# A change to a kernel

A Trainium2 kernel in raw Bass. Each change is traced through the code before it is run; then its result is given, and at the end why.

## The inputs

From the reference program:

~~~python
kernel_name = 'mk_seq_postln_d1_jaxref_r4_fd86f1'
_drawn_inputs = setup_inputs
def setup_inputs(seed: int=0):
    np.random.seed(seed)
    _w = jnp.asarray
    def _L0_attn_setup():
        import math
        import jax, jax.numpy as jnp
        import numpy as np
        N_HEADS = 16
        D_EMBED = 256
        key = jax.random.key(seed)
        ks = jax.random.split(key, 5)
        b, l, d = (2, 512, D_EMBED)
        return {'x': jax.random.normal(ks[0], (b, l, d), dtype=jnp.float32), 'w_in': jax.random.normal(ks[1], (3 * d, d), dtype=jnp.float32) * 0.02, 'b_in': jax.random.normal(ks[2], (3 * d,), dtype=jnp.float32) * 0.02, 'w_out': jax.random.normal(ks[3], (d, d), dtype=jnp.float32) * 0.02, 'b_out': jax.random.normal(ks[4], (d,), dtype=jnp.float32) * 0.02}
    _L0_attn_in = _L0_attn_setup()
    def _L0_ffn_setup():
        import jax, jax.numpy as jnp
        import numpy as np
        N_HEAD = 16
        N_ACTIVE = 4
        D_MODEL = 256
        D_ATTN = 64
        B = 4
        S = 512
        key = jax.random.key(seed)
        ks = jax.random.split(key, 6)
        sc = 1.0 / np.sqrt(D_MODEL).astype(np.float32)
        return {'x': jax.random.normal(ks[0], (B, S, D_MODEL), jnp.float32), 'Wq': jax.random.normal(ks[1], (D_MODEL, N_HEAD * D_ATTN), jnp.float32) * sc, 'bq': jnp.zeros((N_HEAD * D_ATTN,), jnp.float32), 'Wk': jax.random.normal(ks[2], (D_MODEL, N_HEAD * D_ATTN), jnp.float32) * sc, 'bk': jnp.zeros((N_HEAD * D_ATTN,), jnp.float32), 'Wv': jax.random.normal(ks[3], (D_MODEL, N_HEAD * D_ATTN), jnp.float32) * sc, 'bv': jnp.zeros((N_HEAD * D_ATTN,), jnp.float32), 'Wr': jax.random.normal(ks[4], (D_MODEL, N_HEAD), jnp.float32) * sc, 'br': jnp.zeros((N_HEAD,), jnp.float32), 'Wo': jax.random.normal(ks[5], (N_ACTIVE * D_ATTN, D_MODEL), jnp.float32) * (1.0 / np.sqrt(N_ACTIVE * D_ATTN).astype(np.float32)), 'bo': jnp.zeros((D_MODEL,), jnp.float32)}
    _L0_ffn_in = _L0_ffn_setup()
    _d = {'L0_attn_x': _L0_attn_in['x'], 'L0_attn_w_in': _L0_attn_in['w_in'], 'L0_attn_b_in': _L0_attn_in['b_in'], 'L0_attn_w_out': _L0_attn_in['w_out'], 'L0_attn_b_out': _L0_attn_in['b_out'], 'L0_ffn_Wq': _L0_ffn_in['Wq'], 'L0_ffn_bq': _L0_ffn_in['bq'], 'L0_ffn_Wk': _L0_ffn_in['Wk'], 'L0_ffn_bk': _L0_ffn_in['bk'], 'L0_ffn_Wv': _L0_ffn_in['Wv'], 'L0_ffn_bv': _L0_ffn_in['bv'], 'L0_ffn_Wr': _L0_ffn_in['Wr'], 'L0_ffn_br': _L0_ffn_in['br'], 'L0_ffn_Wo': _L0_ffn_in['Wo'], 'L0_ffn_bo': _L0_ffn_in['bo']}
    _x0 = _d['L0_attn_x']
    _d['L0_attn_x'] = jax.random.normal(jax.random.fold_in(jax.random.key(seed), 1), (4, 2048, 256), dtype=_x0.dtype)
    del _x0
    return _d
def setup_inputs(seed=0):
    import zlib
    import numpy as np
    out = dict(_drawn_inputs(seed))
    spreads = {'L0_ffn_bq': (0.0, 0.8),
     'L0_ffn_bk': (0.0, 0.8),
     'L0_ffn_bv': (0.0, 0.1),
     'L0_ffn_br': (0.0, 0.1),
     'L0_ffn_bo': (0.0, 0.1)}
    factors = {'L0_attn_b_in': 5.613}
    for name, (base, spread) in spreads.items():
        noise = np.random.default_rng([zlib.crc32(name.encode()), seed]).standard_normal(out[name].shape)
        drawn = base * np.exp(spread * noise) if base else spread * noise
        out[name] = jnp.asarray(drawn.astype(out[name].dtype))
    for name, factor in factors.items():
        out[name] = (out[name] * factor).astype(out[name].dtype)
    return out
~~~

## The kernel

This version passes the check below. Parts that the changes do not touch are left out, as marked.

~~~python
import concourse.bass as bass
from concourse import mybir
from contextlib import ExitStack
F32 = mybir.dt.float32
BF16 = mybir.dt.bfloat16
U32 = mybir.dt.uint32
I32 = mybir.dt.int32
ALU = mybir.AluOpType
ACT = mybir.ActivationFunctionType
AX = mybir.AxisListType
ds = bass.ds
P = 128
B, L, D = 4, 2048, 256
NT = L // P
KC = D // P
CH = 512
NCH = L // CH
TPC = CH // P
AH, AD = 16, D // 16
GH = P // AD
FH, FD = 4, 64
NR = 16
# ... lines 23 to 30 left out
A_SLOTS = 4
UNITS = 4
CREDIT = A_SLOTS
def schedule(mode):
# ... lines 35 to 39 left out
    if mode == "AF":
        for u in units:
            A = lambda *i: [("A", u, n) for n in i]
            proj = u % UNITS == 0
            F, T = [("F", u, 0), ("F", u, 1)], [("T", u, 0), ("T", u, 1)]
# ... lines 45 to 50 left out
    F = lambda u: [("F", u, 0), ("F", u, 1)] * (u < 2 * UNITS)
    T = lambda u: [("T", u, 0), ("T", u, 1)]
    P = lambda u, i: [("P", u, i)] * (u % UNITS == 0)
# ... lines 54 to 65 left out
def build(nc, x, w_in, b_in, w_out, b_out, wq, bq, wk, bk, wv, bv, wr, br, wo, bo, out):
    ctx = ExitStack()
    with ctx:
        sb = lambda name, shape, dt=F32: ctx.enter_context(nc.sbuf_tensor(name, shape, dt))
        sem = lambda name: ctx.enter_context(nc.semaphore(name))
        ctx.enter_context(nc.allow_non_contiguous_dma(reason="bias columns"))
        x1_dram = nc.dram_tensor("x1_rows", [NT, P, D], F32).ap()
        ident = sb("ident", [P, P])
        w_inT = sb("w_inT", [P, KC, 3 * D])
        w_outT = sb("w_outT", [P, KC, D])
        wo_sb = sb("wo_sb", [P, KC, D])
        wr_sb = sb("wr_sb", [P, KC, NR])
        b_in_rows = sb("b_in_rows", [P, 3 * D])
        b_out_rows = sb("b_out_rows", [P, D])
        bo_rows = sb("bo_rows", [P, D])
        br_row = sb("br_row", [1, NR])
        qk_bias = sb("qk_bias", [P, 4])
        wv_sel = sb("wv_sel", [P, KC, FH * FD])
        bv_sel = sb("bv_sel", [P, FH * FD])
        wqk_sel = sb("wqk_sel", [P, KC, 2, 2 * FD])
        bqk_sel = sb("bqk_sel", [P, 2])
# ... lines 87 to 94 stand in the diff
        shared = sb("shared", [P, 2 * L])
        probs = shared[:, 0:L]
        probsT = shared[:, L:2 * L].rearrange("p (f k) -> p f k", f=HALF)
        y = shared[:, :].rearrange("p (t d) -> p t d", t=NT)
        qk32 = shared[:, 0:L].rearrange("p (s n) -> p s n", s=4)
# ... lines 100 to 112 stand in the diff
        nmax = sb("nmax", [P, HALF, NT, AH])
        esum = sb("esum", [P, HALF, NT, AH])
        att = sb("att", [P, NT, AH])
# ... lines 116 to 118 left out
        mv = sb("mv", [P, NT, 2])
# ... lines 120 to 124 left out
        xsum = sb("xsum", [P, KC])
        route = sb("route", [1, 4 * NR])
        top_i = sb("top_i", [1, 8], U32)
        head_i = sb("head_i", [1, 8], I32)
        ps = ctx.enter_context(nc.psum_tensor("ps", [P, 8, CH], F32))
        O_BANK, FP_BANK = 6, 7
        bank = lambda n: ps[:, n, :]
        bank_rows = lambda n: ps[:, n, :].rearrange("p (t d) -> p t d", d=D)
        const_in = sem("const_in")
        const_made = sem("const_made")
# ... lines 135 to 140 stand in the diff
        q32_ready = sem("q32_ready")
        k32_ready = sem("k32_ready")
        q_split = sem("q_split")
        k_split = sem("k_split")
        stack_in = [sem("stack_in_even"), sem("stack_in_odd")]
        filled = sem("filled")
        min_ready = sem("min_ready")
        fmin_ready = sem("fmin_ready")
        tile_read = sem("tile_read")
        pv_done = sem("pv_done")
        o_rec = sem("o_rec")
        o_read = sem("o_read")
        comb = sem("comb")
        comb_e = sem("comb_e")
        v_ready = sem("v_ready")
        v_read = sem("v_read")
        o1_ready = sem("o1_ready")
        o1_tr = sem("o1_tr")
        o1T_ready = sem("o1T_ready")
        res_in = sem("res_in")
        res_ready = sem("res_ready")
        yp_ready = sem("yp_ready")
        y_ready = sem("y_ready")
# ... lines 164 to 166 left out
        n_ready = sem("n_ready")
        n_out = sem("n_out")
        x1_tr = sem("x1_tr")
        x1T_ready = sem("x1T_ready")
        rt = sem("rt")
        rt_mm = sem("rt_mm")
        rt_e = sem("rt_e")
        wv_in = sem("wv_in")
        fv_ready = sem("fv_ready")
        fv_read = sem("fv_read")
        fpw_in = sem("fpw_in")
# ... lines 178 to 184 stand in the diff
        LN_STEPS, BN_STEPS = 6, 3
        COMB_STEPS = 6
        ROUTE_STEPS = 11
        N_CONST = 8
        HEAD_DMAS = 12
        SEL_DMAS = 8
        PROJ = (FH + 1) * NCH
# ... lines 192 to 209 left out
        PA, PAF, PF = Phase("A"), Phase("AF"), Phase("F")
        def filled_before(b):
            return 0 if b is None else BODIES * (PA.tiles + PAF.tiles * b)
        def mins_before(b):
            return 0 if b is None else BODIES * (len(PA.mins) + len(PAF.mins) * b)
        def flat(ap):
            return ap.rearrange("p a n -> p (a n)")
# ... lines 217 to 224 left out
        def _(sp):
# ... lines 226 to 229 left out
            sp.dma_start(wr_sb[:, :, :], wr.rearrange("(c p) n -> p c n", p=P)).then_inc(const_in, 16)
            sp.dma_start(b_in_rows[:, :], b_in.partition_broadcast(P)).then_inc(const_in, 16)
            sp.dma_start(b_out_rows[:, :], b_out.partition_broadcast(P)).then_inc(const_in, 16)
            sp.dma_start(bo_rows[:, :], bo.partition_broadcast(P)).then_inc(const_in, 16)
# ... lines 234 to 245 stand in the diff
                    sp.wait_ge(k_split, (b + 1) * NCH * K_STEPS)
                    for r in range(GH):
                        sp.wait_ge(filled, before + (hh * (GH - 1) * tiles if r == 0 else (hh * GH + r - 1) * tiles))
                        for side, levels in ((0, Q_LEVEL), (1, K_LEVEL)):
                            for g, lv in enumerate(levels):
                                sp.dma_start(stack[g * AD:(g + 1) * AD, r % 2, side, :],
                                             flat(split[r * AD:(r + 1) * AD, side, ds(hh, 1), lv, :])
# ... lines 253 to 270 stand in the diff
                    sp.dma_start(wv_sel[:, :, ds(h * FD, FD)],
                                 wv[:, ds(i * FD, FD)].rearrange("(c p) n -> p c n", p=P)).then_inc(wv_in, 16)
                    sp.dma_start(bv_sel[:, ds(h * FD, FD)],
                                 bv[ds(i * FD, FD)].partition_broadcast(P)).then_inc(wv_in, 16)
                def load_head(hh):
                    done = (b * PROJ + hh * NCH) * 2
# ... lines 277 to 279 left out
                    for s, (w, bias) in enumerate(((wq, bq), (wk, bk))):
                        for twice in range(2):
                            sp.dma_start(wqk_sel[:, :, s, twice * FD:(twice + 1) * FD],
                                         w[:, ds(i * FD, FD)].rearrange("(c p) n -> p c n", p=P)).then_inc(fpw_in, 16)
                            sp.dma_start(bqk_sel[twice * FD:(twice + 1) * FD, s:s + 1],
                                         bias[ds(i * FD, FD)].rearrange("(p a) -> p a", a=1)).then_inc(fpw_in, 16)
                with sp.Fori(0, 1 if phase is PAF else FH + 1) as hh:
# ... lines 287 to 303 stand in the diff
        def _(pool):
            pool.memset(ident[:, :], 0.0).then_inc(const_made, 1)
            pool.memset(one[:, :], 1.0).then_inc(const_made, 1)
            pool.memset(vals[:, :, :, FD:FD + 1], 1.0).then_inc(const_made, 1)
# ... lines 308 to 336 stand in the diff
                        H = P // 2
                        low, high, every = (0, H), (H, P), (0, P)
                        q_to = lambda i, r: flat(fq[r[0]:r[1], ds(par, 1), i, ds(c * CH, CH)])
# ... lines 340 to 363 left out
                        pool.drain()
                        pool.tensor_copy(k_to(0, high), kr(high)).then_inc(fsp, 1)
                        pool.drain()
# ... lines 367 to 378 stand in the diff
        def _(pe):
            pe.wait_ge(const_made, 4)
            pe.wait_ge(const_in, 16 * N_CONST)
# ... lines 382 to 390 left out
            pe.wait_ge(wT_read, 1)
            for s in range(4):
                last = pe.matmul(ps[:, 6, s:s + 1], buf_c[0:1, s * P:(s + 1) * P], one[:, :],
# ... lines 394 to 433 stand in the diff
                start = filled_before(b) + CREDIT + it * phase.tiles
                if phase is not PF:
# ... lines 436 to 489 left out
            queries_keys(0, ())
            with pe.Fori(0, FH) as h:
# ... lines 492 to 520 stand in the diff
                    pe.wait_ge(k32_ready, (b + 2) * NCH * 2)
# ... lines 522 to 563 stand in the diff
                mins = mins_before(b) + it * len(phase.mins)
                for tile in phase.act:
                    kind, u, n = tile
                    par, jj = u // UNITS, u % UNITS
                    src = ring(phase.slot[tile])
                    if kind == "A":
                        act.wait_ge(min_ready, mins + phase.min_no[tile])
                        where = (slice(None), n % HALF, TPC * jj + n // HALF, ds(it * 2 + par, 1))
                        act.activation(src, src, ACT.Exp, bias=nmax[where], scale=-1.0,
                                       accum_out=esum[where]).then_inc(tile_read, 1)
                    elif kind == "F":
                        if n == 0:
                            act.wait_ge(min_ready, mins + phase.min_no["F", u, 1])
                        act.activation(probs[:, n * TILE:(n + 1) * TILE], src, ACT.Exp,
                                       bias=fnmax[:, :], scale=-1.0).then_inc(tile_read, 1)
# ... lines 579 to 586 left out
            def step(b, phase):
                act.wait_ge(comb, b * COMB_STEPS + 2)
                act.activation(stats32[:, 1:3, :], stats32[:, 1:3, :], ACT.Exp).then_inc(comb_e, 1)
# ... lines 590 to 625 stand in the diff
        def _(dve):
            v_b_in = b_in_rows[:, :].rearrange("p (h c i) -> p c h i", h=AH, c=3)
            dve.wait_ge(const_in, 16 * N_CONST)
# ... lines 629 to 644 left out
            def queries(b, free, used):
                with dve.Fori(0, NCH) as c:
                    k = b * NCH + c
                    level = lambda lv: split[:, 0, :, lv, ds(c * CH, CH)]
                    queries, rest = qk32[:, 0:2, :], rest32[:, 0:2, :]
                    for what, count in free:
                        dve.wait_ge(what, count)
                    dve.wait_ge(filled, used)
                    dve.wait_ge(qk_ready, k * 4 + 2)
                    dve.wait_ge(q_split, k * Q_STEPS)
                    for s in range(2):
                        last = dve.tensor_scalar(qk32[:, s, :], bank(2 + s), qk_bias[:, s:s + 1],
                                                 -float(AD) ** -0.5, ALU.add, ALU.mult)
                    last.then_inc(q32_ready, 1)
                    dve.wait_ge(q32_ready, k + 1)
                    dve.tensor_copy(level(0), queries).then_inc(q_split, 1)
                    dve.wait_ge(q_split, k * Q_STEPS + 1)
                    dve.tensor_tensor(rest, queries, level(0), ALU.subtract).then_inc(q_split, 1)
                    dve.wait_ge(q_split, k * Q_STEPS + 2)
                    dve.tensor_copy(level(1), rest).then_inc(q_split, 1)
                    dve.wait_ge(q_split, k * Q_STEPS + 3)
                    dve.tensor_tensor(level(2), rest, level(1), ALU.subtract).then_inc(q_split, 1)
# ... lines 667 to 707 left out
            def step(b, phase):
                n = NT * AH
                lows = nmax[:, :, :, :].rearrange("p f t a -> p f (t a)")
# ... lines 711 to 717 stand in the diff
                                  ALU.subtract).then_inc(comb, 1)
                dve.wait_ge(comb_e, b + 1)
                dve.tensor_tensor(stats32[:, 1:3, :], stats32[:, 1:3, :], sums, ALU.mult).then_inc(comb, 1)
# ... lines 721 to 723 left out
                dve.reciprocal(stats32[:, 4, :], stats32[:, 3, :]).then_inc(comb, 1)
                dve.wait_ge(comb, base + 5)
# ... lines 726 to 737 stand in the diff
                        last = dve.bn_stats(st[:, t, :], flat(y[:, ds(c * TPC + t, 1), :]))
                    last.then_inc(bn_ready, 1)
                    dve.drain()
                    for t in range(TPC):
                        last = dve.bn_aggr(mv_chunk[:, t, :], st[:, t, :])
                    last.then_inc(bn_ready, 1)
                    dve.wait_ge(bn_ready, k * BN_STEPS + 2)
                    dve.tensor_copy(mv[:, ds(c * TPC, TPC), :], mv_chunk[:, :, :]).then_inc(bn_ready, 1)
                    dve.wait_ge(bn_ready, k * BN_STEPS + 3)
                def norm_factors(n):
# ... lines 748 to 755 left out
                    dve.wait_ge(ln, base + 4)
                    dve.tensor_scalar(newt[:, :], newt[:, :], -0.5, 1.5, ALU.mult, ALU.add).then_inc(ln, 1)
# ... lines 758 to 790 stand in the diff
                                                      route[:, 49:50], route[:, 50:51], route[:, 52:60])
# ... lines 792 to 798 stand in the diff
                dve.wait_ge(rt_e, b + 1)
                dve.reciprocal(rec, total).then_inc(rt, 1)
                dve.wait_ge(rt, base + 4)
# ... lines 802 to 810 left out
                dve.tensor_scalar(order[:, 0:FH], order[:, 0:FH], -1.0, None, ALU.mult).then_inc(rt, 1)
                dve.drain()
                dve.max(back, order).then_inc(rt, 1)
# ... lines 814 to 820 stand in the diff
                        dve.wait_ge(wv_in, (b + 1) * 2 * FH * 16)
                        dve.wait_ge(fv_ready, b * NCH + c + 1)
                        for t in range(TPC):
                            last = dve.tensor_tensor(
                                vals[:, ds(c * TPC + t, 1), :, 0:FD].rearrange("p a h n -> p (a h) n"),
                                ps[:, 2 + 2 * half + t // 2, (t % 2) * D:(t % 2 + 1) * D].rearrange("p (h n) -> p h n", h=FH),
# ... lines 827 to 835 stand in the diff
                    k_to = lambda i: fk[:, 0, i, ds(c * CH, CH)]
# ... lines 837 to 857 left out
                    dve.tensor_copy(k_to(0)[H:P], fmid[H:P, :]).then_inc(fsp, 1)
                    dve.drain()
# ... lines 860 to 871 stand in the diff
                                         ("Wq", "bq", "Wk", "bk", "Wv", "bv", "Wr", "br", "Wo", "bo")]
# ... lines 873 to 883 left out
    out = nc.dram_tensor("out_rows", (B, L, D), _mybir.dt.float32, kind="ExternalOutput").ap()
# ... lines 885 to 887 left out
~~~

## The check

Each version is built for the chip and then run in the instruction-level simulator with its race detector on. The run must end, and the outputs must be finite and agree with the reference within bounds. A version can fail by a data race, a semaphore race, a deadlock, NaN or inf, wrong values, a read of memory that it has not written, or a refusal by the build. The simulator fills memory that was never written with NaN and refuses most reads of bytes that still belong to an earlier tile. The race detector takes semaphore waits and drains, with what follows from them, as order. Queue order serves between TensorE's matmuls and transposes, except in the row-tile case below; on another engine it does not order a compute instruction's write after an earlier compute instruction's read, whatever the distance. It also counts as data races, when nothing orders them, two engines on one PSUM bank and 32-partition quadrant, reads included; two matmuls from different row tiles of one tiling mode into one bank and quadrant; and two Pool instructions in which different Q7 cores both read or both write the same 16 partitions, the cores being counted from each operand's start partition. A wait on an engine's compute instruction covers its earlier compute instructions. Most reads of SBUF or PSUM bytes last written under another tensor's name are refused, padding included.

## Change 1, to the kernel above

~~~diff
--- before.py
+++ after.py
@@ -87,8 +87,13 @@
         one = sb("one", [1, 1])
         split = sb("split", [P, 2, 2, LV, L], BF16)
         stack = sb("stack", [P, 2, 2, L], BF16)
-        fq = sb("fq", [P, 2, 3, L], BF16)
-        fk = sb("fk", [P, 2, 2, L], BF16)
+        fq_mem = sb("fq_mem", [P, 3 * L])
+        fq = fq_mem[:, :].bitcast(BF16).rearrange("p (a s l) -> p a s l", a=2, s=3)
+        fk_mem = sb("fk_mem", [P, 2 * L])
+        fk = fk_mem[:, :].bitcast(BF16).rearrange("p (a s l) -> p a s l", a=2, s=2)
+        rows_q = fq_mem[:, 0:NT * D].rearrange("p (t d) -> p t d", t=NT)
+        rows_k = fk_mem[:, :].rearrange("p (t d) -> p t d", t=NT)
+        stats32 = fq_mem[:, NT * D:NT * D + 6 * NT * AH].rearrange("p (s n) -> p s n", s=6)
         vals = sb("vals", [P, NT, FH, FD + 1])
         x1T = sb("x1T", [P, KC, L])
         fo = sb("fo", [P, NT, FH * FD])
@@ -100,13 +105,11 @@
         rest32 = shared[:, L:2 * L].rearrange("p (s n) -> p s n", s=4)
         w_rows = shared[:, 0:6 * D].rearrange("p (t d) -> p t d", t=6)
         w_out_rows = shared[:, 6 * D:8 * D].rearrange("p (t d) -> p t d", t=KC)
-        stats32 = shared[:, 0:6 * NT * AH].rearrange("p (s n) -> p s n", s=6)
         buf_a = sb("buf_a", [P, TPC * D])
         buf_b = sb("buf_b", [P, TPC * D])
         buf_c = sb("buf_c", [P, TPC * D])
-        rows_in = buf_a[:, :].rearrange("p (t d) -> p t d", t=TPC)
-        chunkT = buf_b[:, :].rearrange("p (c n) -> p c n", c=KC)
-        rows_mid = buf_c[:, :].rearrange("p (t d) -> p t d", t=TPC)
+        xT = [b[:, :].rearrange("p (c n) -> p c n", c=KC) for b in (buf_a, buf_b)]
+        oT = buf_c[:, :].rearrange("p (c n) -> p c n", c=KC)
         f32s = buf_a[:, :].rearrange("p (s n) -> p s n", s=2)
         frest = buf_b[:, :].rearrange("p (s n) -> p s n", s=2)
         fmid = buf_c[:, 0:CH // 2].bitcast(BF16)
@@ -135,6 +138,7 @@
         wT_ready = sem("wT_ready")
         wT_read = sem("wT_read")
         x_in = sem("x_in")
+        mid_in = sem("mid_in")
         x_tr = sem("x_tr")
         xT_ready = sem("xT_ready")
         qk_ready = sem("qk_ready")
@@ -178,7 +182,6 @@
         fp_ready = sem("fp_ready")
         fp_read = sem("fp_read")
         fsp = sem("fsp")
-        fo_stage = sem("fo_stage")
         N_BODY = 2 * UNITS
         BODIES = FH * 2
         Q_STEPS = K_STEPS = 4
@@ -234,12 +237,12 @@
             sp.dma_start(br_row[:, :], row(br)).then_inc(const_in, 16)
             x_rows = x.rearrange("b (t p) d -> (b t) p d", p=P)
             out_tiles = out.rearrange("b (t p) d -> (b t) p d", p=P)
-            def load_x(b, phase, after=True):
+            def load_rows(dst, src, done, free):
                 with sp.Fori(0, NCH) as c:
-                    sp.wait_ge(y_ready, b * 2 * NCH + c if phase else (b * 2 - 1) * NCH if after else 0)
-                    sp.wait_ge(x_tr, (b * 2 * NCH + phase * NCH + c) * TPC)
-                    sp.dma_start(rows_in, x_rows[ds((b * NCH + c) * TPC, TPC), :, :].rearrange("t p d -> p t d")
-                                 ).then_inc(x_in, 16)
+                    for what, count in free:
+                        sp.wait_ge(what, count)
+                    sp.dma_start(dst[:, ds(c * TPC, TPC), :], src(c).rearrange("t p d -> p t d")).then_inc(done, 16)
+            x_chunk = lambda b: lambda c: x_rows[ds((b * NCH + c) * TPC, TPC), :, :]
             def stack_heads(b, before, tiles, load_head=None):
                 with sp.Fori(0, 2) as hh:
                     sp.wait_ge(q_split, (b + 1) * NCH * Q_STEPS)
@@ -253,18 +256,17 @@
                                              ).then_inc(stack_in[r % 2], 16)
                         if load_head and r % UNITS == 0:
                             load_head(hh * 2 + r // UNITS + 1)
-            load_x(0, 0, False)
+            load_rows(rows_k, x_chunk(0), x_in, ())
+            load_rows(rows_q, x_chunk(0), mid_in, ())
             stack_heads(0, 0, PA.tiles // 2)
             def step(b, phase):
-                load_x(b, 1)
+                if phase is PAF:
+                    load_rows(rows_k, x_chunk(b + 1), x_in,
+                              ((y_ready, b * 2 * NCH), (x_tr, (b * 2 + 1) * NCH)))
                 with sp.Fori(0, NCH) as c:
-                    k = b * 2 * NCH + c
-                    sp.wait_ge(n_out, k * 16)
-                    sp.wait_ge(n_ready, (k + 1) * TPC)
-                    sp.dma_start(x1_dram[ds((c + 1) * TPC - TPC, TPC), :, :].rearrange("t p d -> p t d"),
-                                 rows_mid).then_inc(n_out, 16)
-                if phase is PAF:
-                    load_x(b + 1, 0)
+                    sp.wait_ge(n_ready, (b * 2 * NCH + c + 1) * TPC)
+                    sp.dma_start(x1_dram[ds(c * TPC, TPC), :, :].rearrange("t p d -> p t d"),
+                                 y[:, ds(c * TPC, TPC), :]).then_inc(n_out, 16)
                 with sp.Fori(0, FH) as h:
                     sp.wait_ge(rt, (b + 1) * ROUTE_STEPS)
                     i = sp.value_load(head_i[0:1, ds(h % FH, 1)], min_val=0, max_val=NR - 1)
@@ -287,17 +289,15 @@
                     load_head(hh)
                 if phase is PAF:
                     stack_heads(b + 1, filled_before(b), PAF.tiles // 2, load_head)
+                scored = filled_before(b) + BODIES * phase.tiles
+                load_rows(rows_k, lambda c: x1_dram[ds(c * TPC, TPC), :, :], res_in,
+                          ((filled, scored), (n_out, (b * 2 + 1) * NCH * 16)))
+                if phase is PAF:
+                    load_rows(rows_q, x_chunk(b + 1), mid_in, ((filled, scored),))
                 with sp.Fori(0, NCH) as c:
-                    sp.wait_ge(fsp, (b + 1) * PROJ)
-                    sp.wait_ge(y_ready, (b * 2 + 1) * NCH + c)
-                    sp.dma_start(rows_in, x1_dram[ds(c * TPC, TPC), :, :].rearrange("t p d -> p t d")
-                                 ).then_inc(res_in, 16)
-                with sp.Fori(0, NCH) as c:
-                    k = (b * 2 + 1) * NCH + c
-                    sp.wait_ge(n_out, k * 16)
-                    sp.wait_ge(n_ready, (k + 1) * TPC)
+                    sp.wait_ge(n_ready, ((b * 2 + 1) * NCH + c + 1) * TPC)
                     sp.dma_start(out_tiles[ds((b * NCH + c) * TPC, TPC), :, :].rearrange("t p d -> p t d"),
-                                 rows_mid).then_inc(n_out, 16)
+                                 y[:, ds(c * TPC, TPC), :]).then_inc(n_out, 16)
             next_batches(sp, step)
             sp.wait_ge(n_out, B * 2 * NCH * 16)
         @block.gpsimd
@@ -308,29 +308,24 @@
             pool.wait_ge(const_made, 3)
             pool.affine_select(out=ident[:, :], in_=ident[:, :], compare_op=ALU.not_equal, fill=1.0, base=0,
                                pattern=[[-1, P]], channel_multiplier=1).then_inc(const_made, 1)
-            def split_keys(b, used):
+            def split_keys(b):
                 with pool.Fori(0, NCH) as c:
-                    pool.wait_ge(const_in, 16 * N_CONST)
-                    pool.wait_ge(filled, used)
                     k = b * NCH + c
                     level = lambda lv: split[:, 1, :, lv, ds(c * CH, CH)]
                     keys, rest = qk32[:, 2:4, :], rest32[:, 2:4, :]
-                    pool.wait_ge(k32_ready, k * 2 + 2)
-                    pool.tensor_copy(level(0), keys).then_inc(k_split, 1)
-                    pool.drain()
+                    pool.wait_ge(k_split, k * K_STEPS + 1)
                     pool.tensor_tensor(rest, keys, level(0), ALU.subtract).then_inc(k_split, 1)
-                    pool.drain()
-                    pool.tensor_copy(level(1), rest).then_inc(k_split, 1)
-                    pool.drain()
+                    pool.wait_ge(k_split, k * K_STEPS + 3)
                     pool.tensor_tensor(level(2), rest, level(1), ALU.subtract).then_inc(k_split, 1)
-            split_keys(0, 0)
+            split_keys(0)
             def step(b, phase):
                 with pool.Fori(0, NCH) as c:
-                    pool.wait_ge(x_tr, (b * 2 * NCH + NCH + c + 1) * TPC)
-                    pool.tensor_tensor(rows_in, rows_in, b_out_rows[:, :].unsqueeze(1).to_broadcast([P, TPC, D]),
+                    pool.wait_ge(x_tr, (b * 2 + 1) * NCH + c + 1)
+                    rows = rows_q[:, ds(c * TPC, TPC), :]
+                    pool.tensor_tensor(rows, rows, b_out_rows[:, :].unsqueeze(1).to_broadcast([P, TPC, D]),
                                        ALU.add).then_inc(res_ready, 1)
                 if phase is PAF:
-                    split_keys(b + 1, filled_before(b))
+                    split_keys(b + 1)
                 def split_head(hh, par):
                     with pool.Fori(0, NCH) as c:
                         k = b * PROJ + hh * NCH + c
@@ -367,12 +362,9 @@
                 with pool.Fori(0, FH) as h:
                     split_head(h + 1, (h + 1) % 2)
                 with pool.Fori(0, NCH) as c:
-                    pool.wait_ge(o_read, (b + 1) * FH * NT)
-                    k = (b * 2 + 1) * NCH + c
-                    pool.wait_ge(o1_tr, k)
-                    pool.tensor_copy(rows_mid, fo[:, ds(c * TPC, TPC), :]).then_inc(fo_stage, 1)
-                    pool.wait_ge(res_in, (b * NCH + c + 1) * 16)
-                    pool.tensor_tensor(rows_in, rows_in, bo_rows[:, :].unsqueeze(1).to_broadcast([P, TPC, D]),
+                    pool.wait_ge(res_in, (b + 1) * NCH * 16)
+                    rows = rows_k[:, ds(c * TPC, TPC), :]
+                    pool.tensor_tensor(rows, rows, bo_rows[:, :].unsqueeze(1).to_broadcast([P, TPC, D]),
                                        ALU.add).then_inc(res_ready, 1)
             next_batches(pool, step)
         @block.tensor
@@ -394,40 +386,42 @@
                                  start=True, stop=True)
             last.then_inc(wT_ready, 1)
             pe.wait_ge(wT_read, 2)
-            def transpose_x(k):
-                pe.wait_ge(x_in, (k + 1) * 16)
-                for cc in range(KC):
-                    for t in range(TPC):
-                        last = pe.transpose(ps[:, cc, t * P:(t + 1) * P],
-                                            rows_in[:, t, cc * P:(cc + 1) * P], ident[:, :])
-                last.then_inc(x_tr, TPC)
-                pe.wait_ge(xT_ready, k + 1)
-            def project_rows(done, w, bank0, rowsT=chunkT):
+            def project_rows(done, rowsT, w, bank0):
                 for t in range(TPC):
                     for cc in range(KC):
                         last = pe.matmul(ps[:, bank0 + t // 2, (t % 2) * D:(t % 2 + 1) * D],
                                          rowsT[:, cc, t * P:(t + 1) * P], w[:, cc, :],
                                          start=(cc == 0), stop=(cc == KC - 1))
                 last.then_inc(done, 1)
-            def transpose_rows(done, bank0):
+            def transpose_chunk(done, rows, c, bank0):
                 for cc in range(KC):
                     for t in range(TPC):
                         last = pe.transpose(ps[:, bank0 + cc, t * P:(t + 1) * P],
-                                            rows_mid[:, t, cc * P:(cc + 1) * P], ident[:, :])
+                                            rows[:, c * TPC + t, cc * P:(cc + 1) * P], ident[:, :])
                 last.then_inc(done, 1)
-            def queries_keys(b, free):
-                with pe.Fori(0, NCH) as c:
+            def queries_keys(b, free, router=None):
+                def transpose_x(c):
+                    pe.wait_ge(xT_ready, b * 2 * NCH + c)
+                    transpose_chunk(x_tr, rows_k, c, 0)
+                pe.wait_ge(x_in, (b + 1) * NCH * 16)
+                for what, count in free:
+                    pe.wait_ge(what, count)
+                transpose_x(0)
+                transpose_x(1)
+                if router:
+                    router()
+                for c in range(NCH):
                     k = b * NCH + c
-                    for what, count in free:
-                        pe.wait_ge(what, count)
-                    transpose_x(b * 2 * NCH + c)
+                    pe.wait_ge(xT_ready, b * 2 * NCH + c + 1)
                     pe.wait_ge(q32_ready, k)
                     pe.wait_ge(k32_ready, k * 2)
                     for s in range(4):
                         for cc in range(KC):
-                            last = pe.matmul(bank(2 + s), w_inT[:, cc, s * P:(s + 1) * P], chunkT[:, cc, :],
+                            last = pe.matmul(bank(2 + s), w_inT[:, cc, s * P:(s + 1) * P], xT[c % 2][:, cc, :],
                                              start=(cc == 0), stop=(cc == KC - 1))
                         last.then_inc(qk_ready, 1)
+                    if c + 2 < NCH:
+                        transpose_x(c + 2)
             def scores(phase, b, h, qp):
                 it = h * 2 + qp
                 ab = 0 if b is None else b + 1
@@ -492,29 +486,44 @@
                 with pe.Fori(0, 2) as qp:
                     scores(PA, None, h, qp)
             def step(b, phase):
-                with pe.Fori(0, NCH) as c:
-                    pe.wait_ge(tile_read, filled_before(b) + CREDIT)
-                    pe.wait_ge(n_ready, b * 2 * NCH * TPC)
-                    k = b * 2 * NCH + c
-                    transpose_x(k + NCH)
+                def transpose_x(c):
+                    pe.wait_ge(xT_ready, (b * 2 + 1) * NCH + c)
+                    transpose_chunk(x_tr, rows_q, c, 0)
+                def output(c):
+                    pe.wait_ge(o1T_ready, b * 2 * NCH + c + 1)
+                    pe.wait_ge(y_ready, b * 2 * NCH + c)
+                    project_rows(yp_ready, oT, w_outT, 6)
+                pe.wait_ge(mid_in, (b + 1) * NCH * 16)
+                pe.wait_ge(tile_read, filled_before(b) + CREDIT)
+                transpose_x(0)
+                transpose_x(1)
+                for c in range(NCH):
+                    pe.wait_ge(xT_ready, (b * 2 + 1) * NCH + c + 1)
                     pe.wait_ge(v_read, b * NCH + c)
-                    project_rows(v_ready, w_inT[:, :, 2 * D:3 * D], 2)
+                    project_rows(v_ready, xT[c % 2], w_inT[:, :, 2 * D:3 * D], 2)
+                    if c + 2 < NCH:
+                        transpose_x(c + 2)
+                    if c:
+                        output(c - 1)
                     pe.wait_ge(o1_ready, b * NCH + c + 1)
-                    transpose_rows(o1_tr, 4)
-                    pe.wait_ge(o1T_ready, k + 1)
-                    pe.wait_ge(y_ready, k)
-                    project_rows(yp_ready, w_outT, 6)
-                with pe.Fori(0, NCH) as c:
+                    pe.wait_ge(o1T_ready, b * 2 * NCH + c)
+                    transpose_chunk(o1_tr, fo, c, 4)
+                output(NCH - 1)
+                for c in range(NCH):
                     pe.wait_ge(n_ready, (b * 2 * NCH + c + 1) * TPC)
-                    pe.wait_ge(x1T_ready, b * NCH + c)
-                    transpose_rows(x1_tr, 0)
-                pe.wait_ge(rt, b * ROUTE_STEPS + 1)
-                for cc in range(KC):
-                    last = pe.matmul(ps[0:1, 2, 0:NR], xsum[:, cc:cc + 1], wr_sb[:, cc, :],
-                                     start=(cc == 0), stop=(cc == KC - 1))
-                last.then_inc(rt_mm, 1)
+                    if c >= 2:
+                        pe.wait_ge(x1T_ready, b * NCH + c - 1)
+                    transpose_chunk(x1_tr, y, c, 2 * (c % 2))
+                def router():
+                    pe.wait_ge(rt, b * ROUTE_STEPS + 1)
+                    for cc in range(KC):
+                        last = pe.matmul(ps[0:1, 6, 0:NR], xsum[:, cc:cc + 1], wr_sb[:, cc, :],
+                                         start=(cc == 0), stop=(cc == KC - 1))
+                    last.then_inc(rt_mm, 1)
                 if phase is PAF:
-                    queries_keys(b + 1, ((x1T_ready, (b + 1) * NCH), (rt, b * ROUTE_STEPS + 2)))
+                    queries_keys(b + 1, ((x1T_ready, (b + 1) * NCH),), router)
+                else:
+                    router()
                 pe.wait_ge(wv_in, (b + 1) * 2 * FH * 16)
                 if phase is PAF:
                     pe.wait_ge(q32_ready, (b + 2) * NCH)
@@ -522,42 +531,64 @@
                 for c in range(NCH):
                     if c >= 2:
                         pe.wait_ge(fv_read, b * NCH + c - 1)
-                    project_rows(fv_ready, wv_sel, 2 + 2 * (c % 2), x1T[:, :, c * CH:(c + 1) * CH])
+                    project_rows(fv_ready, x1T[:, :, c * CH:(c + 1) * CH], wv_sel, 2 + 2 * (c % 2))
                 with pe.Fori(0, NCH) as c:
                     for s in range(2):
                         project_chunk(b, 0, c, s)
                 with pe.Fori(0, FH) as h:
                     with pe.Fori(0, 2) as qp:
                         scores(phase, b, h, qp)
-                with pe.Fori(0, NCH) as c:
-                    pe.wait_ge(tile_read, filled_before(b) + CREDIT + BODIES * phase.tiles)
-                    k = (b * 2 + 1) * NCH + c
-                    pe.wait_ge(fo_stage, b * NCH + c + 1)
-                    transpose_rows(o1_tr, 4)
-                    pe.wait_ge(o1T_ready, k + 1)
-                    pe.wait_ge(y_ready, k)
-                    project_rows(yp_ready, wo_sb, 6)
+                k = (b * 2 + 1) * NCH
+                def transpose_fo(c):
+                    if c >= 2:
+                        pe.wait_ge(o1T_ready, k + c - 1)
+                    transpose_chunk(o1_tr, fo, c, 2 * (c % 2))
+                pe.wait_ge(tile_read, filled_before(b) + CREDIT + BODIES * phase.tiles)
+                pe.wait_ge(o_read, (b + 1) * FH * NT)
+                transpose_fo(0)
+                transpose_fo(1)
+                for c in range(NCH):
+                    pe.wait_ge(o1T_ready, k + c + 1)
+                    pe.wait_ge(fp_read, (b + 1) * PROJ * 2)
+                    if c >= 2:
+                        pe.wait_ge(y_ready, k + c - 1)
+                    project_rows(yp_ready, xT[c % 2], wo_sb, 4 + 2 * (c % 2))
+                    if c + 2 < NCH:
+                        transpose_fo(c + 2)
             next_batches(pe, step)
         @block.scalar
         def _(act):
             act.wait_ge(const_made, 4)
             act.activation(frec[0:1, :], one[:, :], ACT.Copy).then_inc(tile_read, CREDIT)
-            def chunk_copy(done, src_bank):
-                act.activation(chunkT, ps[:, src_bank:src_bank + 2, :], ACT.Copy).then_inc(done, 1)
-            def keys(b, free):
-                with act.Fori(0, NCH) as c:
+            def chunk_copy(done, dst, src_bank):
+                act.activation(dst, ps[:, src_bank:src_bank + 2, :], ACT.Copy).then_inc(done, 1)
+            def keys(b, free, router=None):
+                def copy_x(c):
+                    act.wait_ge(x_tr, b * 2 * NCH + c + 1)
+                    if c >= 2:
+                        act.wait_ge(qk_ready, (b * NCH + c - 1) * 4)
+                    chunk_copy(xT_ready, xT[c % 2], 0)
+                act.wait_ge(wT_read, 3)
+                for what, count in free:
+                    act.wait_ge(what, count)
+                copy_x(0)
+                copy_x(1)
+                if router:
+                    router()
+                for c in range(NCH):
                     k = b * NCH + c
-                    act.wait_ge(wT_read, 3)
-                    for what, count in free:
-                        act.wait_ge(what, count)
-                    act.wait_ge(x_tr, (b * 2 * NCH + c + 1) * TPC)
-                    act.wait_ge(qk_ready, k * 4)
-                    chunk_copy(xT_ready, 0)
+                    level = lambda lv: split[:, 1, :, lv, c * CH:(c + 1) * CH]
                     act.wait_ge(k_split, k * K_STEPS)
                     for s in (2, 3):
                         act.wait_ge(qk_ready, k * 4 + s + 1)
                         act.activation(qk32[:, s, :], bank(2 + s), ACT.Identity,
                                        bias=qk_bias[:, s:s + 1]).then_inc(k32_ready, 1)
+                    act.wait_ge(k32_ready, k * 2 + 2)
+                    act.activation(level(0), qk32[:, 2:4, :], ACT.Copy).then_inc(k_split, 1)
+                    if c + 2 < NCH:
+                        copy_x(c + 2)
+                    act.wait_ge(k_split, k * K_STEPS + 2)
+                    act.activation(level(1), rest32[:, 2:4, :], ACT.Copy).then_inc(k_split, 1)
             def exps(phase, b, h, qp):
                 it = h * 2 + qp
                 start = filled_before(b) + it * phase.tiles
@@ -590,36 +621,47 @@
                 def roots(n):
                     act.wait_ge(ln, n * LN_STEPS + 1)
                     act.activation(rstd[:, :], var[:, :], ACT.Sqrt).then_inc(ln_sq, 1)
-                with act.Fori(0, NCH) as c:
-                    k = b * 2 * NCH + c
-                    act.wait_ge(x_tr, (k + NCH + 1) * TPC)
-                    act.wait_ge(yp_ready, k)
-                    chunk_copy(xT_ready, 0)
-                    act.wait_ge(o1_tr, k + 1)
-                    act.wait_ge(v_ready, b * NCH + c + 1)
-                    chunk_copy(o1T_ready, 4)
+                def copy_x(c):
+                    act.wait_ge(x_tr, (b * 2 + 1) * NCH + c + 1)
+                    if c < 2:
+                        act.wait_ge(yp_ready, b * 2 * NCH)
+                    else:
+                        act.wait_ge(v_ready, b * NCH + c - 1)
+                    chunk_copy(xT_ready, xT[c % 2], 0)
+                copy_x(0)
+                copy_x(1)
+                for c in range(NCH):
+                    if c + 2 < NCH:
+                        copy_x(c + 2)
+                    act.wait_ge(o1_tr, b * 2 * NCH + c + 1)
+                    act.wait_ge(yp_ready, b * 2 * NCH + c)
+                    chunk_copy(o1T_ready, oT, 4)
                 roots(b * 2)
-                with act.Fori(0, NCH) as c:
+                for c in range(NCH):
                     act.wait_ge(x1_tr, b * NCH + c + 1)
-                    act.activation(x1T[:, :, ds(c * CH, CH)], ps[:, 0:2, :], ACT.Copy).then_inc(x1T_ready, 1)
-                act.wait_ge(rt, b * ROUTE_STEPS + 3)
-                act.activation(route[:, NR:2 * NR], route[:, 0:NR], ACT.Exp, bias=route[:, 48:49],
-                               accum_out=route[:, 49:50]).then_inc(rt_e, 1)
+                    chunk_copy(x1T_ready, x1T[:, :, c * CH:(c + 1) * CH], 2 * (c % 2))
+                def router():
+                    act.wait_ge(rt, b * ROUTE_STEPS + 3)
+                    act.activation(route[:, NR:2 * NR], route[:, 0:NR], ACT.Exp, bias=route[:, 48:49],
+                                   accum_out=route[:, 49:50]).then_inc(rt_e, 1)
                 if phase is PAF:
-                    keys(b + 1, ((yp_ready, (b * 2 + 1) * NCH), (n_ready, (b * 2 + 1) * NCH * TPC)))
+                    keys(b + 1, ((n_out, (b * 2 + 1) * NCH * 16), (filled, filled_before(b))), router)
+                else:
+                    router()
                 with act.Fori(0, FH) as h:
-                    act.wait_ge(n_ready, (b * 2 + 1) * NCH * TPC)
+                    act.wait_ge(n_out, (b * 2 + 1) * NCH * 16)
                     if phase is PAF:
                         act.wait_ge(q_split, (b + 2) * NCH * Q_STEPS)
                         act.wait_ge(k_split, (b + 2) * NCH * K_STEPS)
                     with act.Fori(0, 2) as qp:
                         exps(phase, b, h, qp)
-                with act.Fori(0, NCH) as c:
-                    act.wait_ge(fsp, (b + 1) * PROJ)
+                act.wait_ge(fsp, (b + 1) * PROJ)
+                for c in range(NCH):
                     k = (b * 2 + 1) * NCH + c
                     act.wait_ge(o1_tr, k + 1)
-                    act.wait_ge(yp_ready, k)
-                    chunk_copy(o1T_ready, 4)
+                    if c >= 2:
+                        act.wait_ge(yp_ready, k - 1)
+                    chunk_copy(o1T_ready, xT[c % 2], 2 * (c % 2))
                 roots(b * 2 + 1)
             next_batches(act, step)
         @block.vector
@@ -711,7 +753,6 @@
                 sums = esum[:, :, :, :].rearrange("p f t a -> p f (t a)")
                 base = b * COMB_STEPS
                 dve.wait_ge(tile_read, filled_before(b) + CREDIT)
-                dve.wait_ge(k_split, (b + 1) * NCH * K_STEPS)
                 dve.tensor_tensor(stats32[:, 0, :], lows[:, 0, :], lows[:, 1, :], ALU.min).then_inc(comb, 1)
                 dve.wait_ge(comb, base + 1)
                 dve.tensor_tensor(stats32[:, 1:3, :], stats32[:, 0:1, :].to_broadcast([P, HALF, n]), lows,
@@ -726,12 +767,12 @@
                 dve.tensor_tensor(att[:, :, :].rearrange("p t a -> p (t a)"), stats32[:, 3, :], stats32[:, 4, :],
                                   ALU.mult).then_inc(comb, 1)
                 dve.drain()
-                def add_rows(k, c):
+                def add_rows(k, c, rows, bank0):
                     dve.wait_ge(yp_ready, k + 1)
                     dve.wait_ge(res_ready, k + 1)
                     for j in range(2):
-                        last = dve.tensor_tensor(y[:, ds(c * TPC + 2 * j, 2), :], bank_rows(6 + j),
-                                                 rows_in[:, 2 * j:2 * j + 2, :], ALU.add)
+                        last = dve.tensor_tensor(y[:, ds(c * TPC + 2 * j, 2), :], bank_rows(bank0 + j),
+                                                 rows[:, ds(c * TPC + 2 * j, 2), :], ALU.add)
                     last.then_inc(y_ready, 1)
                     dve.drain()
                     for t in range(TPC):
@@ -758,33 +799,36 @@
                     dve.wait_ge(ln, base + 5)
                     dve.tensor_tensor(rstd[:, :], rstd[:, :], newt[:, :], ALU.mult).then_inc(ln, 1)
                     dve.drain()
-                def norm_chunk(k, c):
-                    dve.wait_ge(n_out, k * 16)
+                def norm_chunk(c):
                     for t in range(TPC):
                         at = c * TPC + t
-                        last = dve.tensor_scalar(rows_mid[:, t, :], flat(y[:, ds(at, 1), :]), mv[:, ds(at, 1), 0],
+                        rows = flat(y[:, ds(at, 1), :])
+                        last = dve.tensor_scalar(rows, rows, mv[:, ds(at, 1), 0],
                                                  rstd[:, ds(at, 1)], ALU.subtract, ALU.mult)
                     last.then_inc(n_ready, TPC)
-                with dve.Fori(0, NCH) as c:
-                    k = b * 2 * NCH + c
+                def attend(c):
+                    heads = lambda ap: ap.rearrange("p t (h i) -> p t h i", h=AH)
+                    out_rows = heads(fo[:, ds(c * TPC, TPC), :])
                     dve.wait_ge(v_ready, b * NCH + c + 1)
-                    dve.wait_ge(o1_tr, k)
-                    dve.wait_ge(n_out, b * 2 * NCH * 16)
-                    heads = lambda ap: ap.rearrange("p t (h i) -> p t h i", h=AH)
+                    dve.wait_ge(o1_tr, b * 2 * NCH)
                     for j in range(2):
-                        last = dve.tensor_tensor(heads(rows_mid[:, 2 * j:2 * j + 2, :]), heads(bank_rows(2 + j)),
+                        last = dve.tensor_tensor(out_rows[:, 2 * j:2 * j + 2], heads(bank_rows(2 + j)),
                                                  v_b_in[:, 2:3, :, :].to_broadcast([P, 2, AH, AD]), ALU.add)
                     last.then_inc(v_read, 1)
                     dve.wait_ge(v_read, b * NCH + c + 1)
-                    dve.tensor_tensor(heads(rows_mid), heads(rows_mid),
+                    dve.tensor_tensor(out_rows, out_rows,
                                       att[:, ds(c * TPC, TPC), :].unsqueeze(3).to_broadcast([P, TPC, AH, AD]),
                                       ALU.mult).then_inc(o1_ready, 1)
-                    add_rows(k, c)
+                attend(0)
+                with dve.Fori(0, NCH - 1) as c:
+                    attend(c + 1)
+                    dve.wait_ge(n_out, b * 2 * NCH * 16)
+                    dve.wait_ge(k_split, (b + 1) * NCH * K_STEPS)
+                    add_rows(b * 2 * NCH + c, c, rows_q, 6)
+                add_rows(b * 2 * NCH + NCH - 1, NCH - 1, rows_q, 6)
                 norm_factors(b * 2)
                 with dve.Fori(0, NCH) as c:
-                    dve.wait_ge(o1_tr, b * 2 * NCH + NCH)
-                    dve.wait_ge(x1_tr, b * NCH + c)
-                    norm_chunk(b * 2 * NCH + c, c)
+                    norm_chunk(c)
                 base = b * ROUTE_STEPS
                 logits, probs_r = route[:, 0:NR], route[:, NR:2 * NR]
                 best, order, low, total, rec, back = (route[:, 32:40], route[:, 40:48], route[:, 48:49],
@@ -792,7 +836,7 @@
                 dve.wait_ge(x1T_ready, (b + 1) * NCH)
                 dve.tensor_reduce(xsum[:, :], x1T[:, :, :], AX.X, ALU.add).then_inc(rt, 1)
                 dve.wait_ge(rt_mm, b + 1)
-                dve.scalar_tensor_tensor(logits, ps[0:1, 2, 0:NR], 1.0 / L, br_row[:, :],
+                dve.scalar_tensor_tensor(logits, ps[0:1, 6, 0:NR], 1.0 / L, br_row[:, :],
                                          ALU.mult, ALU.add).then_inc(rt, 1)
                 dve.wait_ge(rt, base + 2)
                 dve.tensor_reduce(low, logits, AX.X, ALU.max, negate=True).then_inc(rt, 1)
@@ -814,7 +858,7 @@
                 dve.wait_ge(rt, base + 10)
                 dve.tensor_scalar(head_i[:, :], back, -1.0, None, ALU.mult).then_inc(rt, 1)
                 if phase is PAF:
-                    queries(b + 1, (), filled_before(b))
+                    queries(b + 1, ((n_out, (b * 2 + 1) * NCH * 16),), filled_before(b))
                 with dve.Fori(0, NCH // 2) as pair:
                     for half in range(2):
                         c = pair * 2 + half
@@ -827,9 +871,8 @@
                                 bv_sel[:, :].rearrange("p (h n) -> p h n", h=FH), ALU.add)
                         last.then_inc(fv_read, 1)
                 with dve.Fori(0, NCH) as c:
-                    dve.wait_ge(n_out, (b * 2 + 1) * NCH * 16)
                     if phase is PAF:
-                        dve.wait_ge(x_tr, (b * 2 + 3) * NCH * TPC)
+                        dve.wait_ge(x_tr, (b * 2 + 3) * NCH)
                         dve.wait_ge(qk_ready, (b + 2) * NCH * 4)
                     H = P // 2
                     q_to = lambda i: fq[:, 0, i, ds(c * CH, CH)]
@@ -860,12 +903,13 @@
                 with dve.Fori(0, FH) as h:
                     with dve.Fori(0, 2) as qp:
                         minima(phase, b, h, qp)
-                with dve.Fori(0, NCH) as c:
-                    add_rows((b * 2 + 1) * NCH + c, c)
+                with dve.Fori(0, NCH // 2) as pair:
+                    for half in range(2):
+                        c = pair * 2 + half
+                        add_rows((b * 2 + 1) * NCH + c, c, rows_k, 4 + 2 * half)
                 norm_factors(b * 2 + 1)
                 with dve.Fori(0, NCH) as c:
-                    dve.wait_ge(o1_tr, (b + 1) * 2 * NCH)
-                    norm_chunk((b * 2 + 1) * NCH + c, c)
+                    norm_chunk(c)
             next_batches(dve, step)
 _INS = ["x", "w_in", "b_in", "w_out", "b_out"]
 _ALL = ["L0_attn_" + n for n in _INS] + ["L0_ffn_" + n for n in
~~~

### Trace

1. Hunks in order.
 - Allocation: `fq`, `fk` become bf16 views of `fq_mem` (3L floats) and `fk_mem` (2L). `rows_q`, `rows_k`, `stats32` alias them; `xT`, `oT` alias `buf_a/b/c`.
 - Semaphores: `mid_in` added, `fo_stage` removed. `x_tr`, `o1_tr`, `x1_tr` count chunks.
 - SP: `load_rows` replaces `load_x`. Stores come from `y`. The residual loads drop `fsp`.
 - Pool: `split_keys` keeps two subtracts. Bias adds go in place on `rows_q`, `rows_k`.
 - PE: x transposes pipelined over `xT`; router to bank 6; FFN output to banks 4-7.
 - ACT: copies to `xT`, `oT`; takes the key copies `level(0)`, `level(1)`.
 - DVE: `attend` into `fo`, norm in place in `y`, waits moved.

2. Layout, in bytes per partition. `fq` parity 0 is 0..12288 and parity 1 is 12288..24576. `rows_q` is 16*256*4 = 0..16384. `stats32` is 16384..22528, inside 24576. `fk` parity 0 is 0..8192 and parity 1 is 8192..16384; `rows_k` covers all of it. Each alias has one tensor name, and total SBUF is unchanged.

3. Does the new k_split handshake hold? For chunk k, ACT makes 4k+1 and Pool waits for it, then makes 4k+2. ACT waits for that and makes 4k+3; Pool waits and makes 4k+4. ACT's next `k_split` wait is 4(k+1) before it rewrites `qk32`. Two engines increment, but always alternately through waits. Pool rewrites `rest` only after ACT's next level(0), which follows Pool's last read. Pool's lost `filled` wait is now in ACT's `free`, ahead of the first increment. Closed by `pool.wait_ge(k_split, k * K_STEPS + 1)`.

4. Can the attention pipeline lock up? PE, b=0: tx0, tx1 (xT_ready 5), v0, tx2 (6), o1 transpose 0 (o1_ready 1), v1, tx3 (7), output(0), then o1_ready 2. ACT: copies 0 and 1, copy 2 (x_tr 7, v_ready 1), o1T 1, copy 3 (x_tr 8, v_ready 2). DVE: attend(0), attend(1) (v_ready 2, issued before output(0)), then add_rows(0) on yp_ready 1, issued before PE's wait for o1_ready 2. Middle trip: v2 waits for v_read 2, which attend(1) gives. Last trip: output(3) waits for y_ready 3 and o1T_ready 4; DVE then adds chunk 3. No cycle.

5. Are the PSUM banks ordered there? x uses 0-1 behind `xT_ready`; v uses 2-3 behind `v_read`; o1 uses 4-5 behind `o1T_ready`; output uses 6-7 behind `y_ready`. x1 transposes alternate 0-1 and 2-3, and from c=2 wait for `x1T_ready` of chunk c-2. The router's bank 6 follows `rt` step 1, after all adds. Later work in bank 6 follows `wv_in`, whose loads SP issues only after `rt` is complete. The Trainium skill's PSUM page keeps engines apart by bank and quadrant; these waits do.

6. `xT` reuse: key copies from c=2 wait for `qk_ready` of chunk c-2. In the FFN tail ACT first waits `fsp >= (b+1)*PROJ`, then from c=2 for `yp_ready`. In the next step c<2 waits `yp_ready >= b*2*NCH`. `buf_a` and `buf_b` are protected.

7. `y` in place: SP stores after `n_ready`. DVE's `queries`, ACT's `keys` and the `exps` wait `n_out >= (b*2+1)*64`. The next attention adds wait `n_out` and the `k_split` total. `fo` is rewritten after `o1_tr >= 8b`, the new count of 8 chunks a batch. Closed.

8. Early reload of `rows_k` with x(b+1): it waits `x_tr >= (2b+1)*4` and `y_ready >= 8b`, so the transposes of x(b) and the previous FFN adds have read it. Head 0's DVE split waits `x_tr >= (2b+3)*4`. Pool's heads depend on later PE projections. Closed.

9. The tail load is next:
 `scored = filled_before(b) + BODIES * phase.tiles`
 `load_rows(rows_k, ..., res_in, ((filled, scored), (n_out, ...)))`.
 `filled` at `scored` means that every PE score tile is filled, so PE has read `fk`. Is Pool also finished writing `fk`? Its loop is `with pool.Fori(0, FH) as h: split_head(h + 1, (h + 1) % 2)`: trips are head 1 parity 1, head 2 parity 0, head 3 parity 1, head 4 parity 0. Head 4 is a surplus fifth projection. `PROJ = (FH + 1) * NCH` = 20 counts it, and SP loads weights for `hh * 2 + r // UNITS + 1`, up to 4. Scores run for h in 0..3 only, so no score consumes head 4.

10. Bytes for head 4, chunk 3: `fk[:, 0, i, 1536:2048]` is 3072..4096 and 7168..8192. `rows_k` chunks 0 and 1 are written by DMA at 0..4096 and 4096..8192. Pool's `pool.tensor_copy(k_to(0, high), kr(high)).then_inc(fsp, 1)` and the DMA write the same bytes.

11. Is there an order between them? P tiles sit at `u % UNITS == 0`, two positions in each of two bodies, so head 4's four chunks are projected during head 3. Its last chunk comes near unit 4 of the last body, and score tiles follow it. A projection reaches `f32s` before Pool splits it. PE needs `fp_read` to reuse the projection bank, which covers at most the copy out, not Pool's final split. SP's remaining waits are `filled` and an `n_out` count long reached. None waits for the final `fsp`. The removed line was exactly `sp.wait_ge(fsp, (b + 1) * PROJ)`, and ACT still needs its own copy of that wait after all its exps. Lines inside `scores` and ACT's body are left out, but head 4 has no consumer whose wait would close the gap.

12. The same gap applies to `load_rows(rows_q, x_chunk(b + 1), mid_in, ((filled, scored),))`: head 4 writes `fq` parity 0, bytes 0..12288, inside `rows_q`. Pool's later bias add follows its splits in program order, but that orders nothing against the DMA write that precedes it.

13. Other aliases of `fq_mem`: `stats32` lies in parity 1, last written for head 3, whose split must precede head 3's scores; DVE waits `tile_read` for all of them. That closes.

14. Weighing: counts, banks and the new pipelines close. The open place is the unordered pair of Pool's surplus head-4 split and SP's DMA into `rows_k` (and `rows_q` with PAF), first met at the end of step 0. Timing may separate them, yet the detector asks for a wait. The forecast is a data race on `fk_mem` or `fq_mem`. The remaining doubt is an `fsp` wait in the omitted score lines.

Verdict before the run: it fails with a data race (chance of passing: 20 in 100).

### Result

The version failed with a data race.

~~~text
RaceCondition: Single-core race (core 0)
WRITE(fk_mem) without proper synchronization with prior op READ(fk_mem) which is Pool instruction #219, but this WRITE is only synchronized with Pool instructions through #213. The current op is SDMA packets on HWDGE queue of SP (qSPDynamicHW) engines 0,1,2,3,4,5,6,7,8,9,10,11,12,13,14,15 (#456 on engine 0).
Prior Instruction I-1685 :  PL TensorTensor out=[dt.float32@buf_b_set+512:[[1024, 64], [1, 512]]] in=[dt.float32@buf_a_set+512:[[1024, 64], [1, 512]], dt.bfloat16@fk_mem_set:R[Pool_tmp_1682][[8192, 64], [1, 512]]] op=AluOpType.subtract 
Current Instruction I-1250 :  SP DMACopy out=[dt.float32@fk_mem_set:R[SP_tmp_1244][[4096, 128], [256, 4], [1, 256]], R64[SP_bcreg0_lo:SP_bcreg0_hi]] in=[dt.float32@x1_rows_set:R[SP_tmp_1248][[256, 128], [32768, 4], [1, 256]], R64[SP_bcreg0_lo:SP_bcreg0_hi]] queue=qSPDynamicHW mode=Copy oob_is_err=True cce_op=AluOpType.bypass single_packet=False ant_dge_precooked=True  update:S[res_in]+=16
~~~

## Trying a fix

Steps 9 to 12 found this. Pool instruction #219 (I-1685) reads `fk_mem` on 64 partitions in the split; SP's I-1250 overwrites it, ordered only through Pool #213. SP must wait for the step's last `fsp`, once before both tail loads, since `rows_q` has the same gap.

~~~diff
--- before.py
+++ after.py
@@ -291,4 +291,5 @@
                     stack_heads(b + 1, filled_before(b), PAF.tiles // 2, load_head)
                 scored = filled_before(b) + BODIES * phase.tiles
+                sp.wait_ge(fsp, (b + 1) * PROJ)
                 load_rows(rows_k, lambda c: x1_dram[ds(c * TPC, TPC), :, :], res_in,
                           ((filled, scored), (n_out, (b * 2 + 1) * NCH * 16)))
~~~

The count takes in every DVE and Pool split of the step, so both tail loads follow the surplus head. SP has issued all head weights before this wait, so no cycle appears, and ACT waits for the same count. The next step's increments come after ACT's wait, through the output projection. The kept `filled` wait still covers the score reads. What remains is a second alias fault behind this one, perhaps where lines are left out. Chance of passing: 84 in 100.

The patched version passed the check.

The run confirms that the new `fsp` wait removes the race and adds no deadlock; the patched version was not run on a chip. It cures the fault. What it gives up is overlap of both tail loads with Pool's last split, even for `rows_k` chunks 2 and 3 and `rows_q` chunk 3, which lie in parity 1. No run tested the `rows_q` load alone, so its separate need rests on the code.

## Why change 1 failed

A wait orders a write after the work that its count includes, after the earlier compute instructions of the engine whose compute instruction it counts, and after what that work itself was ordered behind, and not after another engine's work beyond that. `filled` at `scored` counts PE's tiles for heads 0 to 3, not Pool's split of head 4. The rule is the checker's: waits and drains give order. Before the change the `x1_dram` load went to `buf_a` under the `fsp` wait, the `x` loads went to `buf_a` too, and no DMA in the printed code wrote `fk` or `fq`.

A chip would be exposed too: the Trainium skill's architecture overview says engines are independent and that unsynchronised access to one memory is a real hazard. Head 4 is never scored, but a late Pool store into `fk` would overwrite loaded `x1_dram` rows.

The trace in hindsight. Steps 9 to 11 decided it for `rows_k`, and step 12 for `rows_q`. Step 10 paired the DMA with Pool's store; the message names a Pool read, with the same missing order.

Step 7 calls the `o1_tr` count of 8 chunks a batch new, but the old `transpose_rows` already added one per chunk; of the transpose counts only `x_tr` changed its unit.

Step 11 placed head 4's last chunk and described `fp_read` partly from left-out lines; the message settles the doubt about an unseen `fsp` order. The `rows_q` gap was real in the failing code but not reached by the first run. The patched version closes it, since SP meets the one `fsp` wait before it issues either load.

To carry over. When a DMA destination is moved onto a buffer that another engine fills ahead of use, check that its waits cover the last fill, a surplus one that nobody consumes included, and not just the consumers' progress.
